# A change to a kernel

A Trainium2 kernel in raw Bass. Each change is traced through the code before it is run; then its result is given, and at the end why.

## The inputs

From the reference program:

~~~python
kernel_name = 'mk_decoder_postln_d1_seqx_r4_b64eb7'
~~~

The reference program's inputs, by name, type and shape:

~~~text
x: float32 [16, 256, 256]
ctx_1024: float32 [16, 256, 256]
L0_attn_w_qkv: float32 [768, 256]
L0_attn_w_out: float32 [256, 256]
L0_xattn_wq_w: float32 [256, 256]
L0_xattn_wq_b: float32 [256]
L0_xattn_wk_w: float32 [256, 256]
L0_xattn_wk_b: float32 [256]
L0_xattn_wv_w: float32 [256, 256]
L0_xattn_wv_b: float32 [256]
L0_ffn_router_prob: float32 [4, 512, 4]
L0_ffn_norm_w: float32 [256]
L0_ffn_norm_b: float32 [256]
L0_ffn_q_w: float32 [256, 256]
L0_ffn_q_b: float32 [256]
L0_ffn_k_w: float32 [256, 256]
L0_ffn_k_b: float32 [256]
L0_ffn_v_w: float32 [256, 256]
L0_ffn_v_b: float32 [256]
L0_ffn_o_w: float32 [256, 256]
L0_ffn_o_b: float32 [256]
~~~

## The kernel

This version passes the check below. Parts that the changes do not touch are left out, as marked.

~~~python
from contextlib import ExitStack
import concourse.bass as bass
from concourse import mybir
F32 = mybir.dt.float32
BF16 = mybir.dt.bfloat16
ALU = mybir.AluOpType
ACT = mybir.ActivationFunctionType
AX = mybir.AxisListType
NB, S, D = 16, 256, 256
P = 128
H1, D1 = 16, D // 16
H3, D3 = 8, D // 8
PREFIX = 16
EPS = 1e-5
NEG = -1.0e30
STACK_ROWS = (((0, 3, 1), (3, 5, 1), (5, 6, 1)), ((1, 6, 2), (2, 5, 2), (0, 1, 1)))
MROW = 96
NESTED = ((128, 0, 0, 128), (64, 0, 128, 192), (32, 0, 192, 256), (128, 1, 0, 64))
NESTED_OUT = ((0, 128, 0, 0, 128), (0, 64, 0, 128, 256), (0, 64, 1, 0, 64), (64, 128, 1, 0, 32))
Q3_USED = (256, 192, 128, 128, 64, 64, 64, 64)
ROWS3 = 4
T3_COLS = tuple(Q3_USED[u] + Q3_USED[ROWS3 + u] for u in range(ROWS3))
def rows3(u):
    return slice(D3 * u, D3 * u + D3)
def place3(h):
    m, u = h // ROWS3, h % ROWS3
    return u, (0 if m == 0 else Q3_USED[u])
LAG = {"P": 0, "A": 1, "B": 2, "C1": 2, "C": 3}
CONST_COLS = {}
# ... lines 30 to 34 left out
CONST_W = _at
def build(nc, xT, x, ctxT, consts, w1_qkvT, w1_oT, w2_qT, w2_kT, w2_vT, b2, bv2, w3_qT, w3_kT, w3_vT,
          w3_oT, b3, bv3, bo3, out):
    with ExitStack() as ctx:
        def sb(name, shape, dt=F32):
            return ctx.enter_context(nc.sbuf_tensor(name, shape, dt))
        def psum(name, shape):
            return ctx.enter_context(nc.psum_tensor(name, shape, F32))
        def sem(name):
            return ctx.enter_context(nc.semaphore(name))
        stacks1_dram = nc.dram_tensor("stacks1_dram", [2, 6, D, S], BF16, kind="Internal").ap()
        W1 = sb("W1", [P, 2, 3 * D])
        W1o = sb("W1o", [P, 2, D])
        W2q, W2k, W2v = sb("W2q", [P, 2, D]), sb("W2k", [P, 2, D]), sb("W2v", [P, 2, D])
        W3q, W3k, W3v, W3o = (sb(n, [P, 2, D]) for n in ("W3q", "W3k", "W3v", "W3o"))
        B2 = sb("B2", [P, 2, 2])
        B2v = sb("B2v", [P, D])
        B3 = sb("B3", [P, 4, 2])
        B3v = sb("B3v", [P, D])
        B3o = sb("B3o", [P, 2, D])
        CST = sb("CST", [P, CONST_W])
        ident = CST[:, CONST_COLS["ident"][0]:CONST_COLS["ident"][1]]
        identb = sb("identb", [P, P], BF16)
        MASKS = {"mask_q0": ("causal",) * 4, "mask_k0": ("bandT",) * 2}
# ... lines 59 to 63 left out
        XT = sb("XT", [P, 2, S])
        XR = sb("XR", [P, 2, D])
# ... lines 66 to 79 left out
        CT = sb("CT", [P, 2, S])
# ... lines 81 to 87 left out
        XN = sb("XN", [P, 2, S])
# ... lines 89 to 106 left out
        acc = psum("acc", [P, 2, 2, S])
# ... lines 108 to 116 left out
        proj2, attn2 = sem("proj2"), sem("attn2")
        proj3, scores3, mrows3, scoresT3, pv3, attn3 = (
            sem(n) for n in ("proj3", "scores3", "mrows3", "scoresT3", "pv3", "attn3"))
        high1, mid1, exp1 = sem("high1"), sem("mid1"), sem("exp1")
        act2, pT2 = sem("act2"), sem("pT2")
        v1_ready, v2_ready, xn_ready = sem("v1_ready"), sem("v2_ready"), sem("xn_ready")
        v3_plain, v3_ready = sem("v3_plain"), sem("v3_ready")
        x1_ready, x2_ready, z2_ready, out_ready = (
            sem(n) for n in ("x1_ready", "x2_ready", "z2_ready", "out_ready"))
        qk3_ready, exp3 = sem("qk3_ready"), sem("exp3")
        low1, y3_ready, select1, x1b_ready = (
            sem(n) for n in ("low1", "y3_ready", "select1", "x1b_ready"))
        rstd_ready = {i: sem(f"rstd_ready{i}") for i in (0, 1, 3)}
        evac1, max1, msplit1, mcopy1, norm1, ln1 = (
            sem(n) for n in ("evac1", "max1", "msplit1", "mcopy1", "norm1", "ln1"))
        rec2, max2, ln2 = sem("rec2"), sem("max2"), sem("ln2")
        max3, msplit3, mcopy3, norm3, ln3 = (
            sem(n) for n in ("max3", "msplit3", "mcopy3", "norm3", "ln3"))
        N_EV1, N_QK3, N_ACT2, N_LN1, N_LN2, N_LN3 = 2, 4, 7, 8, 9, 10
        N_SC1, N_SC3, N_T1, N_T3 = 12, 5, 12, 6
        N_NORM1, N_SEL1 = 8, 8
        FILLS = {"A2_0": ("r0", "A", max1, N_SC1, N_SC1 - 1), "A2_1": ("r1", "A", max1, N_SC1, N_SC1),
                 "K2": ("m0", "B", act2, N_ACT2, 2), "V2": ("m1", "B", v2_ready, 1, 1),
                 "X1T": ("m0", "B", act2, N_ACT2, 3), "Q2": ("m0", "B", act2, N_ACT2, 5),
                 "Pq": ("a0", "P", evac1, N_EV1, 1), "S2": ("m0", "B", act2, N_ACT2, 7),
                 "C2_0": ("r0", "C", max3, N_SC3, N_SC3), "C2_1": ("r1", "C", max3, N_SC3, N_SC3),
                 "Pk": ("a1", "P", evac1, N_EV1, 2), "PT2": ("m0", "B", pT2, 1, 1),
                 "Y2": ("m0", "B", ln2, N_LN2, 2), "mT1": ("r0", "A", mcopy1, 2, 1),
                 "mT3": ("r1", "C", mcopy3, 1, 1), "Pv": ("m1", "P", v1_ready, 1, 1),
                 "C3_0": ("r0", "C", exp3, N_T3, N_T3), "C3_1": ("r1", "C", exp3, N_T3, N_T3),
                 "A3_2": ("r1", "A", exp1, N_T1, N_T1), "Z": ("m0", "C1", xn_ready, 4, 4),
                 "C4": ("m0", "C", ln3, N_LN3, 4), "C1q": ("m1", "C1", qk3_ready, N_QK3, 2),
                 "C1k": ("r0", "C1", qk3_ready, N_QK3, 4), "A4": ("m0", "A", ln1, N_LN1, 2),
                 "C1v": ("m1", "C1", v3_plain, 1, 1)}
        BANKS = {"m0": misc[:, 0, :], "m1": misc[:, 1, :], "r0": row_ps[:, 0, :], "r1": row_ps[:, 1, :],
                 "a0": acc[:, 0].rearrange("p i q -> p (i q)"), "a1": acc[:, 1].rearrange("p i q -> p (i q)"),
                 "c0": col_ps[:, 0, :], "c1": col_ps[:, 1, :]}
        ROW_BANKS3 = ("r0", "r1", "c0", "c1")
        COL_BANKS3 = ("c0", "c1", "r0", "r1")
        COL_BANKS1 = ("c0", "c1", "r1")
        def bank_of(fill):
            return BANKS[FILLS[fill][0]]
        def fixed(t):
            return type(t) is int
        def on(stage, t):
            return not fixed(t) or 0 <= t - LAG[stage] < NB
        def early(t):
            return fixed(t) and t == 1
        def wait(eng, s, n):
            if not fixed(n) or n > 0:
                eng.wait_ge(s, n)
        def bank_free(pe, t, fill):
            order = list(FILLS)
            n = order.index(fill)
            same = [m for m in range(len(order)) if FILLS[order[m]][0] == FILLS[fill][0]]
            if not fixed(t):
                m = same[same.index(n) - 1]
                _, stage, s, per, after = FILLS[order[m]]
                pe.wait_ge(s, (t - LAG[stage] - (0 if m < n else 1)) * per + after)
                return
            for m in same:
                _, stage, s, per, after = FILLS[order[m]]
                seq = min(t - LAG[stage] - (0 if m < n else 1), NB - 1)
                if seq >= 0:
                    pe.wait_ge(s, seq * per + after)
        def steps(eng, run):
            for t in range(4):
                run(t, t % 2)
            with eng.Fori(4, NB - 3, 2) as t:
                run(t, 0)
                run(t + 1, 1)
            for t in range(NB - 2, NB + LAG["C"]):
                run(t, t % 2)
        def wait_weights(eng, t):
            if fixed(t) and t == 1:
                eng.wait_ge(weights_in, 16 * 6)
            if fixed(t) and t == 2:
                eng.wait_ge(weights3_in, 16 * 10)
        block = ctx.enter_context(nc.Block())
        @block.sync
        def _(sp):
            n = 0
            def load(dst, src, landed):
                sp.dma_start(dst, src).then_inc(landed, 16)
            def load_weights(pairs, landed):
                for dst, src in pairs:
                    load(dst[:], src.rearrange("(k p) o -> p k o", p=P), landed)
            w1 = w1_qkvT.rearrange("(k p) o -> p k o", p=P)
            load(W1[:, :, 0:2 * D], w1[:, :, 0:2 * D], w1_in)
# ... lines 206 to 211 left out
            def load_weights3():
                load_weights(((W3q, w3_qT), (W3k, w3_kT), (W3v, w3_vT), (W3o, w3_oT)), weights3_in)
                load(B3[:], b3, weights3_in)
                load(B3v[:], bv3.partition_broadcast(P), weights3_in)
                sp.wait_ge(pool_ready, 8)
                for r0, r1, tile, f0, f1 in NESTED_OUT:
                    load(B3o[r0:r1, tile, f0:f1], bo3[f0:f1].partition_broadcast(r1 - r0), weights3_in)
            def run(t, odd):
                p, a, c = (t - LAG[x] for x in ("P", "A", "C"))
                def count(n):
                    return n if fixed(n) else sp.snap(n)
                def bounce_out(i, part, ready, n, wrote):
                    first, end, step = STACK_ROWS[i][part]
                    copies = len(range(first, end, step))
                    sp.wait_ge(ready, n)
                    sp.dma_start(stacks1_dram[i, first:end:step].rearrange("s (p m) t -> p s (m t)", p=P),
                                 parts1[:, i, part:part + 1, :, :].rearrange("p s m t -> p s (m t)")
                                 .broadcast_to([P, copies, 2 * S])).then_inc(wrote, 16)
                def stack(dst, i, wrote):
                    sp.wait_ge(wrote, count(48 * p + 48))
                    sp.dma_start(dst[0:MROW].rearrange("p h t -> p (h t)"), stacks1_dram[i].rearrange(
                        "s (d h) t -> (s d) (h t)", d=D1)).then_inc(stacks1_in, 16)
                def next_input():
                    sp.wait_ge(proj1, count(3 * p + 3))
                    sp.dma_start(XT[:], xT[:, :, bass.ds(count(p * S + S), S)]).then_inc(xT_in, 16)
                if on("A", t):
                    wait(sp, v2_ready, count(a))
                    wait(sp, ln1, count((a - 1) * N_LN1 + 2))
                    sp.dma_start(XR[:], x[:, bass.ds(count(a * 2), 2), :]).then_inc(x_in, 16)
                    sp.dma_start(CT[:], ctxT[:, :, bass.ds(count(a * S), S)]).then_inc(ctxT_in, 16)
                if on("P", t):
                    wait(sp, stacks1_in, count(32 * p))
                    bounce_out(0, 0, high1, count(2 * p + 1), q_out1)
                    bounce_out(0, 1, mid1, count(2 * p + 1), q_out1)
                    bounce_out(0, 2, low1, count(2 * p + 1), q_out1)
                    if not fixed(t) or t > 0:
                        stack(Q1[:, odd], 0, q_out1)
                    bounce_out(1, 0, high1, count(2 * p + 2), k_out1)
                    if fixed(t) and t == 0:
                        next_input()
                    bounce_out(1, 1, mid1, count(2 * p + 2), k_out1)
                    bounce_out(1, 2, low1, count(2 * p + 2), k_out1)
                    if fixed(t) and t == 0:
                        stack(Q1[:, odd], 0, q_out1)
                    elif not fixed(t) or t + 1 < NB:
                        next_input()
                    stack(K1[:, odd], 1, k_out1)
                if fixed(t) and t == 0:
                    load_weights3()
                if on("C", t):
                    sp.wait_ge(out_ready, count(2 * c + 2))
                    sp.dma_start(out[:, bass.ds(count(c * 2), 2), :], OUT[:]).then_inc(out_stored, 16)
            steps(sp, run)
            sp.wait_ge(out_stored, 16 * NB)
        @block.gpsimd
        def _(pool):
            nc.gpsimd.memset(V1[:], 1.0).then_inc(pool_ready, 1)
            for zeroed in (XN, OT3, nmax3, nmaxp3, B3o):
                nc.gpsimd.memset(zeroed[:], 0.0).then_inc(pool_ready, 1)
            nc.gpsimd.memset(ones32[:], 1.0).then_inc(pool_ready, 1)
            nc.gpsimd.memset(minus_half[:], -0.5).then_inc(pool_ready, 1)
            pool.wait_ge(pool_ready, 8)
            def select(t, g, block):
                a = t - LAG["A"]
                n = 2 * g + block
                pool.wait_ge(exp1, N_T1 * a + 3 * g + 2 + block)
                nc.gpsimd.tensor_tensor(pool_fence[:, n:n + 1], minus_half[:, 0:1], minus_half[:, 0:1], ALU.add)
                if block == 0:
                    p = PT1[:, g, 0:2, :].rearrange("p f (u w q) -> p (f u) w q", u=2, w=2)[:, :, 0, :]
                else:
                    p = PT1[:, g, 2, :].rearrange("p (u q) -> p u q", u=4)
                nc.gpsimd.affine_select(p, p, [[0, 4], [1, P]], ALU.is_ge, fill_zero, base=0,
                                        channel_multiplier=-1).then_inc(select1, 1)
            fill_zero = pool.to_reg(0.0)
            def low_part(rest, parts, mid, low, i, n):
                pool.wait_ge(mid, n)
                nc.gpsimd.tensor_tensor(parts[:, i, 2, :, :].rearrange("p m t -> p (m t)"), rest[:, i, :],
                                        parts[:, i, 1, :, :].rearrange("p m t -> p (m t)"),
                                        ALU.subtract).then_inc(low, 1)
            def root(i, ready, n, seq, norms=1):
                pool.wait_ge(ready, n)
                nc.gpsimd.tensor_tensor(rstd[:, i:i + norms, :], vare[:, i:i + norms, :],
                                        minus_half[:, 0:2 * norms].rearrange("p (n q) -> p n q", q=2), ALU.pow)\
                    .then_inc(rstd_ready[i], 1)
                pool.wait_ge(rstd_ready[i], 2 * seq + 1)
                nc.gpsimd.tensor_tensor(shift[:, i:i + norms, :], rstd[:, i:i + norms, :],
                                        nmean[:, i:i + 1, :].broadcast_to([P, norms, 2]), ALU.mult)\
                    .then_inc(rstd_ready[i], 1)
            def run(t, odd):
                wait_weights(pool, t)
                p, a, b, c1, c = (t - LAG[x] for x in ("P", "A", "B", "C1", "C"))
                if on("B", t):
                    root(0, ln1, N_LN1 * b + N_LN1, b)
                    pool.wait_ge(x1_ready, 2 * b + 2)
                    nc.gpsimd.tensor_tensor(X1b[:], X1[:], B2v[:].unsqueeze(1).broadcast_to([P, 2, D]), ALU.add)\
                        .then_inc(x1b_ready, 1)
                if on("C", t):
                    pool.wait_ge(v3_plain, c + 1)
                    nc.gpsimd.tensor_tensor(V3[:], V3_plain[:], B3v[:].unsqueeze(1).broadcast_to([P, 2, D]), ALU.add)\
                        .then_inc(v3_ready, 1)
                if on("P", t):
                    for i in range(2):
                        low_part(rest1, parts1, mid1, low1, i, 2 * p + i + 1)
                if on("B", t):
                    root(1, ln2, N_LN2 * b + N_LN2, b, norms=2)
                for g in range(4):
                    for block in range(2):
                        if on("A", t):
                            select(t, g, block)
                if on("C", t):
                    root(3, ln3, N_LN3 * c + N_LN3, c)
                if on("C1", t):
                    pool.wait_ge(x2_ready, 2 * c1 + 2)
                    if on("C", t):
                        pool.wait_ge(out_ready, 2 * c + 2)
                    nc.gpsimd.tensor_tensor(Y3[:], X2x2[:], B3o[:], ALU.add).then_inc(y3_ready, 1)
            steps(pool, run)
        @block.scalar
        def _(act):
            def mid_part(rest, parts, evac, n, mid, i):
                act.wait_ge(evac, n)
                nc.scalar.activation(parts[:, i, 1, :, :].rearrange("p m t -> p (m t)"), rest[:, i, :],
                                     ACT.Copy).then_inc(mid, 1)
            def norm_end(i, y, dst, seq, ready, root=None):
                act.wait_ge(rstd_ready[i if root is None else root], 2 * seq + 2)
                for q in range(2):
                    nc.scalar.activation(dst[:, q, :], y[:, q, :], ACT.Identity, bias=shift[:, i, q:q + 1],
                                         scale=rstd[:, i, q:q + 1]).then_inc(ready, 1)
            def biased(dst, i, fill):
                for m in range(2):
                    nc.scalar.activation(dst[:, m, :], bank_of(fill)[:, m * S:m * S + S],
                                         ACT.Identity, bias=B2[:, i, m:m + 1]).then_inc(act2, 1)
            def high_part(t, i, fill):
                act.wait_ge(proj1, 3 * t + 1 + i)
                wait(act, (q_out1, k_out1)[i], 48 * t)
                nc.scalar.activation(parts1[:, i, 0, :, :].rearrange("p m t -> p (m t)"), bank_of(fill),
                                     ACT.Copy).then_inc(high1, 1)
            def copy_V1(t, odd):
                act.wait_ge(proj1, 3 * t + 3)
                if fixed(t):
                    act.wait_ge(pool_ready, 1)
                wait(act, pv1, 4 * (t - LAG["A"]))
                nc.scalar.activation(V1[:, odd].rearrange("p k h e -> p (k h) e")[:, :, 0:D1],
                                     bank_of("Pv").rearrange("p (m d) -> p m d", d=D1),
                                     ACT.Copy).then_inc(v1_ready, 1)
            def run(t, odd):
                wait_weights(act, t)
                b = t - LAG["B"]
                if on("B", t):
# ... lines 361 to 363 left out
                    act.wait_ge(proj2, 5 * b + 2)
                    nc.scalar.activation(V2[:].rearrange("p m f -> p (m f)"), bank_of("V2"),
                                         ACT.Copy).then_inc(v2_ready, 1)
                    act.wait_ge(proj2, 5 * b + 3)
                    nc.scalar.activation(X1T[:].rearrange("p m t -> p (m t)"), bank_of("X1T"),
                                         ACT.Copy).then_inc(act2, 1)
                    act.wait_ge(proj2, 5 * b + 4)
# ... lines 371 to 374 left out
                if on("B", t):
                    act.wait_ge(max2, 3 * b + 3)
                    for q, (lo, hi) in enumerate(((0, 128), (128, 384))):
                        nc.scalar.activation(P2[:].rearrange("p c k -> p (c k)")[:, lo:hi],
                                             bank_of("S2")[:, lo:hi], ACT.Exp,
                                             bias=bias2[:, q:q + 1], scale=1.0 / 16.0,
                                             accum_out=sum2[:, q:q + 1]).then_inc(act2, 1)
                if on("P", t):
                    high_part(t, 1, "Pk")
                if on("B", t):
                    act.wait_ge(attn2, 2 * b + 1)
                    nc.scalar.activation(PT2[:].rearrange("p c k -> p (c k)"), bank_of("PT2")[:, 0:384],
                                         ACT.Copy).then_inc(pT2, 1)
                a, c = t - LAG["A"], t - LAG["C"]
                if on("P", t):
                    mid_part(rest1, parts1, evac1, N_EV1 * t + 2, mid1, 1)
                for k in range(2):
                    if on("C", t):
# ... lines 393 to 397 left out
                        nc.scalar.activation(PT3[:, k, 2:4, 0:T3_COLS[2]], row_ps[:, :, 0:T3_COLS[2]], ACT.Exp,
                                             scale=1.0 / 16.0).then_inc(exp3, 1)
                    if on("P", t) and k == 0:
                        copy_V1(t, odd)
                    if on("B", t) and k == 1:
                        norm_end(2, Y2, Z2, b, z2_ready, root=1)
                for j in range(N_T1):
                    if on("A", t):
# ... lines 406 to 408 left out
                        nc.scalar.activation(PT1[:, j // 3, j % 3, :], BANKS[COL_BANKS1[j % 3]], ACT.Exp,
                                             scale=0.25).then_inc(exp1, 1)
                    if on("B", t) and j == 5:
                        norm_end(1, Y2, X2x2, b, x2_ready)
                if on("C1", t):
                    c1 = t - LAG["C1"]
                    for i in range(2):
                        act.wait_ge(proj3, 4 * c1 + 2 + i)
                        for m in range(2):
                            nc.scalar.activation((Q3, K3)[i][:, m, :], bank_of(("C1q", "C1k")[i])[:, m * S:m * S + S],
                                                 ACT.Identity, bias=B3[:, 2 + i, m:m + 1]).then_inc(qk3_ready, 1)
                if on("C", t):
                    wait(act, out_stored, 16 * c)
                    norm_end(3, Y3, OUT, c, out_ready)
                if on("C1", t):
                    act.wait_ge(proj3, 4 * c1 + 4)
                    nc.scalar.activation(V3_plain[:].rearrange("p m f -> p (m f)"), bank_of("C1v"),
                                         ACT.Copy).then_inc(v3_plain, 1)
            steps(act, run)
        @block.vector
        def _(dve):
# ... lines 430 to 432 left out
            def prepare_constants():
                nc.vector.tensor_copy(identb[:], ident).then_inc(const_ready, 1)
                for n, blocks in MASKS.items():
                    for i, block_mask in enumerate(blocks):
                        nc.vector.tensor_copy(masks[n][:, i * P:i * P + P], cst(block_mask)).then_inc(const_ready, 1)
                dve.wait_ge(low1, 2)
                for i in range(2):
                    nc.vector.tensor_copy(K1[MROW:P, i, :, :], cst("pick1", MROW, P).unsqueeze(2).broadcast_to([32, H1, S]))\
                        .then_inc(const_ready, 1)
                nc.vector.tensor_copy(pick3[:], cst("pick3").unsqueeze(2).broadcast_to([P, H3, P]))\
                    .then_inc(const_ready, 1)
            def norm_stats(i, y, s):
                for q in range(2):
                    nc.vector.bn_stats(stats[:, i, q, :], y[:, q, :]).then_inc(s, 1)
            def norm_aggregate(i, s, n):
                dve.wait_ge(s, n + 2)
                nc.vector.memset(fence[:, N_SC1 + i:N_SC1 + i + 1], 0.0)
                for q in range(2):
                    nc.vector.bn_aggr(mv[:, i, q, :], stats[:, i, q, :]).then_inc(s, 1)
            def norm_moments(i, s, n):
                dve.wait_ge(s, n + 4)
                nc.vector.tensor_scalar(vare[:, i, :], mv[:, i, :, 1], EPS, None, ALU.add).then_inc(s, 1)
                nc.vector.tensor_scalar(nmean[:, i, :], mv[:, i, :, 0], -1.0, None, ALU.mult).then_inc(s, 1)
            def norm_moments_twice(i, s, n):
                dve.wait_ge(s, n + 4)
                var = mv[:, i, :, 1]
                nc.vector.tensor_scalar(vare[:, i, :], var, EPS, 0.25, ALU.add, ALU.mult).then_inc(s, 1)
                nc.vector.tensor_scalar(vare[:, i + 1, :], var, 1.0 + EPS, EPS * EPS, ALU.mult, ALU.add).then_inc(s, 1)
                nc.vector.tensor_scalar(nmean[:, i, :], mv[:, i, :, 0], -1.0, None, ALU.mult).then_inc(s, 1)
            def norm(i, y, s, base, n):
                norm_stats(i, y, s)
                norm_aggregate(i, s, base + n)
                norm_moments(i, s, base + n)
            def split_max(nmax, nmaxp, heads, maxes, n_max, split, base):
                dve.wait_ge(maxes, n_max)
                nc.vector.tensor_copy(nmaxp[:, :, 0:heads], nmax[:]).then_inc(split, 1)
                dve.wait_ge(split, base + 1)
                nc.vector.tensor_tensor(nmaxp[:, :, heads:2 * heads], nmax[:], nmaxp[:, :, 0:heads],
                                        ALU.subtract).then_inc(split, 1)
            def maxima3_first(c, us):
                for u in us:
                    dve.wait_ge(scores3, N_SC3 * c + u + 1)
                    nc.vector.tensor_reduce(nmax3[:, 0].rearrange("p (m u) -> p m u", m=2)[:, :, u],
                                            BANKS[ROW_BANKS3[u]].rearrange("p (m k) -> p m k", m=2),
                                            AX.X, ALU.max, negate=True).then_inc(max3, 1)
            def maxima3_last(c):
                dve.wait_ge(scores3, N_SC3 * c + N_SC3)
                nc.vector.tensor_reduce(nmax3[:, 1, 0:2], row_ps[:, :, 0:S], AX.X, ALU.max, negate=True)\
                    .then_inc(max3, 1)
            def split_max3(c):
                each = nmax3[:].unsqueeze(2).broadcast_to([P, 2, ROWS3, H3])
                dve.wait_ge(max3, N_SC3 * c + N_SC3)
                nc.vector.tensor_copy(nmaxp3[:, :, :, 0:H3], each).then_inc(msplit3, 1)
                dve.wait_ge(msplit3, 2 * c + 1)
                nc.vector.tensor_tensor(nmaxp3[:, :, :, H3:2 * H3], each, nmaxp3[:, :, :, 0:H3],
                                        ALU.subtract).then_inc(msplit3, 1)
            def copy_max3(c):
                dve.wait_ge(mrows3, c + 1)
                nc.vector.tensor_copy(mrow3[:], bank_of("mT3").bitcast(BF16)[:, 0:S]).then_inc(mcopy3, 1)
            def copy_max(mrow, fill, ready, n, copied):
                dve.wait_ge(ready, n)
                nc.vector.tensor_copy(mrow[MROW:P, :], bank_of(fill)[MROW:P, :].bitcast(BF16)[:, 0:S])\
                    .then_inc(copied, 1)
            def spread_max(mrow, dst, heads, copied, n):
                dve.wait_ge(copied, n)
                nc.vector.tensor_copy(dst, mrow[MROW:P, :].unsqueeze(1).broadcast_to([32, heads, S]))\
                    .then_inc(copied, 1)
            def row_maxima(j, heads, dst, scores, n, done):
                dve.wait_ge(scores, n)
                nc.vector.tensor_reduce(dst, row_ps[:, j % 2, :].rearrange("p (h k) -> p h k", h=heads),
                                        AX.X, ALU.max, negate=True).then_inc(done, 1)
            def masked_maxima(j, nmax, scores, n):
                dve.wait_ge(scores, n)
                nc.vector.memset(fence[:, j:j + 1], 0.0)
                for u in range(2):
                    h = 2 * (j - 4) + u
                    last = nc.vector.tensor_tensor_reduce(
                        unused[:, h, :], row_ps[:, j % 2, u * S:u * S + S], mask_last[:], -1.0, 3.0e38,
                        ALU.add, ALU.min, nmax[:, 1, h:h + 1])
                last.then_inc(max1, 1)
            def rest1_of(t, i, fill):
                dve.wait_ge(high1, 2 * t + i + 1)
                nc.vector.tensor_tensor(rest1[:, i, :], bank_of(fill), parts1[:, i, 0, :, :].rearrange(
                    "p m t -> p (m t)"), ALU.subtract).then_inc(evac1, 1)
            def divide1(a, half):
                done = N_NORM1 * a + 4 * half
                dve.wait_ge(pv1, 4 * a + 2 * half + 2)
                nc.vector.transpose(OS1[:, half].rearrange("p w b e -> p (w b e)"),
                                    acc[:, half].rearrange("p w q -> p (w q)")).then_inc(norm1, 1)
                dve.wait_ge(norm1, done + 1)
                nc.vector.reciprocal(rsum1[:, half], OS1[:, half, :, :, D1]).then_inc(norm1, 1)
                dve.wait_ge(norm1, done + 2)
                nc.vector.tensor_tensor(ON1[:, half].rearrange("p b w d -> p w b d"), OS1[:, half, :, :, 0:D1],
                                        rsum1[:, half].unsqueeze(3).broadcast_to([P, 2, S // 32, D1]),
                                        ALU.mult).then_inc(norm1, 1)
                dve.wait_ge(norm1, done + 3)
                nc.vector.transpose(OT1[:, half, :], ON1[:, half].rearrange("p b w d -> p (b w d)"))\
                    .then_inc(norm1, 1)
            def divide3(c):
                dve.wait_ge(pv3, c + 1)
                for half, n in ((0, 0), (1, 6)):
                    places = [x for x in NESTED if x[1] == half]
                    for rows, k, t0, t1 in places:
                        nc.vector.reciprocal(rsum3[0:rows, k, t0:t1], acc[0:rows, k, 1, t0:t1]).then_inc(norm3, 1)
                    dve.wait_ge(norm3, 8 * c + n + len(places))
                    for rows, k, t0, t1 in places:
                        nc.vector.tensor_tensor(OT3[0:rows, k, t0:t1], acc[0:rows, k, 0, t0:t1],
                                                rsum3[0:rows, k, t0:t1], ALU.mult).then_inc(norm3, 1)
            def run(t, odd):
                wait_weights(dve, t)
                if fixed(t) and t == 1:
                    dve.wait_ge(pool_ready, 8)
                    prepare_constants()
                    rest1_of(t, 0, "Pq")
                    rest1_of(t, 1, "Pk")
                a, b, c1, c = (t - LAG[x] for x in ("A", "B", "C1", "C"))
                for j in range(N_SC1):
                    if on("A", t) and j < 4:
                        row_maxima(j, 4, nmax1[:, 0, 4 * j:4 * j + 4], scores1, N_SC1 * a + j + 1, max1)
                    elif on("A", t):
                        masked_maxima(j, nmax1, scores1, N_SC1 * a + j + 1)
                    if on("B", t) and j == 0:
                        dve.wait_ge(ln1, N_LN1 * b + 2)
                        norm_stats(0, Y1, ln1)
                    if on("B", t) and j == 1:
                        norm_aggregate(0, ln1, N_LN1 * b + 2)
                    if on("B", t) and j == 2:
                        norm_moments(0, ln1, N_LN1 * b + 2)
                if on("A", t):
                    split_max(nmax1, nmaxp1, H1, max1, N_SC1 * a + N_SC1, msplit1, 2 * a)
                if on("P", t) and not early(t):
                    rest1_of(t, 0, "Pq")
                if on("C", t):
                    maxima3_first(c, (0, 1))
                if on("B", t):
                    dve.wait_ge(proj2, 5 * b + 5)
                    for q, (lo, hi) in enumerate(((0, 128), (128, 384))):
                        nc.vector.tensor_reduce(nmax2[:, q:q + 1], bank_of("S2")[:, lo:hi], AX.X, ALU.max,
                                                negate=True).then_inc(max2, 1)
                    dve.wait_ge(max2, 3 * b + 2)
                    nc.vector.tensor_scalar(bias2[:], nmax2[:], 1.0 / 16.0, None, ALU.mult).then_inc(max2, 1)
                if on("C", t):
                    maxima3_first(c, (2, 3))
                    maxima3_last(c)
                    split_max3(c)
                if on("A", t):
                    copy_max(mrow1, "mT1", mrows1, a + 1, mcopy1)
                if on("C", t):
                    copy_max3(c)
                if on("P", t) and not early(t):
                    rest1_of(t, 1, "Pk")
                if on("A", t):
                    spread_max(mrow1, Q1[MROW:P, 1 - odd, :, :], H1, mcopy1, 2 * a + 1)
                if on("B", t):
                    dve.wait_ge(act2, N_ACT2 * b + 7)
                    nc.vector.reciprocal(rsum2[:], sum2[:]).then_inc(rec2, 1)
                    dve.wait_ge(rec2, b + 1)
                    dve.wait_ge(attn2, 2 * b + 2)
                    dve.wait_ge(x1b_ready, b + 1)
                    wait(dve, z2_ready, 2 * b)
                    wait(dve, x2_ready, 2 * b)
                    for q in range(2):
                        nc.vector.scalar_tensor_tensor(out=Y2[:, q, :], in0=bank_of("Y2")[:, q * D:q * D + D],
                                                       scalar=rsum2[:, q:q + 1], in1=X1b[:, q, :],
                                                       op0=ALU.mult, op1=ALU.add).then_inc(ln2, 1)
                    dve.wait_ge(ln2, N_LN2 * b + 2)
                    norm_stats(1, Y2, ln2)
                    norm_aggregate(1, ln2, N_LN2 * b + 2)
                    norm_moments_twice(1, ln2, N_LN2 * b + 2)
                if on("C", t):
                    divide3(c)
                if on("C1", t):
                    dve.wait_ge(proj3, 4 * c1 + 1)
                    for rows, k, t0, t1 in NESTED:
                        nc.vector.tensor_scalar(XN[0:rows, k, t0:t1], bank_of("Z")[0:rows, k * S + t0:k * S + t1],
                                                B3[0:rows, 0, k:k + 1], B3[0:rows, 1, k:k + 1],
                                                ALU.mult, ALU.add).then_inc(xn_ready, 1)
                if on("C", t):
                    dve.wait_ge(attn3, c + 1)
                    dve.wait_ge(y3_ready, c + 1)
                    for r0, r1, tile, f0, f1 in NESTED_OUT:
                        nc.vector.tensor_tensor(Y3[r0:r1, tile, f0:f1], bank_of("C4")[r0:r1, tile * D + f0:tile * D + f1],
                                                Y3[r0:r1, tile, f0:f1], ALU.add).then_inc(ln3, 1)
                    dve.wait_ge(ln3, N_LN3 * c + 4)
                    norm(3, Y3, ln3, N_LN3 * c, 4)
                if on("A", t):
                    divide1(a, 0)
                    divide1(a, 1)
                    dve.wait_ge(attn1, a + 1)
                    dve.wait_ge(x_in, 16 * a + 16)
                    for q in range(2):
                        nc.vector.tensor_tensor(Y1[:, q, :], bank_of("A4")[:, q * D:q * D + D], XR[:, q, :],
                                                ALU.add).then_inc(ln1, 1)
            steps(dve, run)
        @block.tensor
        def _(pe):
            mm = nc.tensor.matmul
            def tokens_by_feature(fill, w, xt, i, cols=S):
                m, k = i // 2, i % 2
                n = S if k == 0 else cols
                return mm(bank_of(fill)[:, m * S:m * S + n], w[:, k, m * P:m * P + P], xt[:, k, 0:n],
                          start=(k == 0), stop=(k == 1), skip_group_check=True)
            def features_by_token(fill, w, xt, q, parts=range(2)):
                for k in parts:
                    last = mm(bank_of(fill)[:, q * D:q * D + D], xt[:, k, q * P:q * P + P], w[:, k, 0:D],
                              start=(k == 0), stop=(k == 1))
                return last
            def turn(fill, src):
                for k in range(2):
                    for q in range(2):
                        last = nc.tensor.transpose(bank_of(fill)[:, k * S + q * P:k * S + q * P + P],
                                                   src[:, q, k * P:k * P + P], ident)
                return last
            def project(t, fill, ready, n, w, xt, i, done):
                if i == 0:
                    pe.wait_ge(ready, n)
                    bank_free(pe, t, fill)
                last = tokens_by_feature(fill, w, xt, i)
                if i == 3:
                    last.then_inc(done, 1)
            def Z(t):
                c = t - LAG["C1"]
                pe.wait_ge(z2_ready, 2 * c + 2)
                bank_free(pe, t, "Z")
                turn("Z", Z2).then_inc(proj3, 1)
            def C1_qk(t, fill, w):
                c = t - LAG["C1"]
                pe.wait_ge(xn_ready, 4 * c + 4)
                bank_free(pe, t, fill)
                for i in range(4):
                    last = tokens_by_feature(fill, w, XN, i, P)
                last.then_inc(proj3, 1)
            def C1_v(t):
                bank_free(pe, t, "C1v")
                bank = bank_of("C1v")
                mm(bank[:, 0:D], XN[:, 0, 0:P], W3v[:, 0, :], start=True, stop=False)
                mm(bank[:, 0:D], XN[:, 1, 0:P], W3v[:, 1, :], start=False, stop=True)
                mm(bank[:, D:2 * D], XN[:, 0, P:S], W3v[:, 0, :], start=True, stop=True).then_inc(proj3, 1)
            def A2_scores(t, j, q1, k1):
                a = t - LAG["A"]
# ... lines 673 to 690 left out
                last.then_inc(scores1, 1)
            def keep_busy(n, bank):
                for _ in range(n):
                    mm(BANKS[bank], idle_work[:, 0:P], idle_work[:], start=True, stop=True)
            def C2_first(t):
# ... lines 696 to 698 left out
                bank_free(pe, t, "C2_1")
                if fixed(t):
                    wait(pe, exp1, N_T1 * (min(t - LAG["A"], NB)))
                else:
                    pe.wait_ge(exp1, N_T1 * (t - LAG["A"]))
# ... lines 704 to 709 left out
            def C2_last(t):
                c = t - LAG["C"]
                pe.wait_ge(max3, N_SC3 * c + 2)
                for u in range(2):
                    last = mm(row_ps[:, u, 0:S], Q3[rows3(u), 0, P:S], K3[rows3(u), 0, :], start=True, stop=True)
                last.then_inc(scores3, 1)
            def turn_max(t, stage, fill, split, nmaxp, ready):
                bank_free(pe, t, fill)
                pe.wait_ge(split, 2 * (t - LAG[stage]) + 2)
                rows = bank_of(fill)[MROW:P, :].bitcast(BF16)
                for q in range(2):
                    last = nc.tensor.transpose(rows[:, q * P:q * P + P], nmaxp[:, q, :], identb[:])
                last.then_inc(ready, 1)
            def turn_max3(t):
                bank_free(pe, t, "mT3")
                pe.wait_ge(msplit3, 2 * (t - LAG["C"]) + 2)
                rows = bank_of("mT3").bitcast(BF16)
                for q in range(2):
                    last = nc.tensor.transpose(rows[:, q * P:q * P + P],
                                               nmaxp3[:, q].rearrange("p u e -> p (u e)"), identb[:])
                last.then_inc(mrows3, 1)
            def turn_X1(t):
                pe.wait_ge(x1_ready, 2 * (t - LAG["B"]) + 2)
                bank_free(pe, t, "X1T")
                turn("X1T", X1).then_inc(proj2, 1)
            def S2(t):
                pe.wait_ge(act2, N_ACT2 * (t - LAG["B"]) + 5)
                bank_free(pe, t, "S2")
                bank = bank_of("S2")
                mm(bank[:, 0:P], identb[:], masks["mask_q0"][:, 0:P], start=True, stop=False)
                for k in range(2):
# ... lines 741 to 747 left out
            def V2_projection(t, i):
                if i == 0:
                    bank_free(pe, t, "V2")
                last = features_by_token("V2", W2v, CT, i // 2, (i % 2,))
                if i == 3:
                    last.then_inc(proj2, 1)
            def turn_P2(t):
                pe.wait_ge(act2, N_ACT2 * (t - LAG["B"]) + 7)
                bank_free(pe, t, "PT2")
                for i in range(3):
                    last = nc.tensor.transpose(bank_of("PT2")[:, i * P:i * P + P], P2[:, i, :], ident)
                last.then_inc(attn2, 1)
            def Y2_product(t):
                b = t - LAG["B"]
                pe.wait_ge(pT2, b + 1)
                pe.wait_ge(v2_ready, b + 1)
                bank_free(pe, t, "Y2")
                bank = bank_of("Y2")
                mm(bank[:, 0:D], PT2[:, 0, :], V2[:, 0, :], start=True, stop=True)
                mm(bank[:, D:2 * D], PT2[:, 1, :], V2[:, 0, :], start=True, stop=False)
                mm(bank[:, D:2 * D], PT2[:, 2, :], V2[:, 1, :], start=False, stop=True).then_inc(attn2, 1)
            def C3_scores(t, k):
# ... lines 770 to 781 left out
                for h, u, col in heads:
                    last = mm(BANKS[COL_BANKS3[u]][:, col:col + Q3_USED[h]], pick3[rows3(u), h, :],
                              mrow3[rows3(u), 0:Q3_USED[h]], start=False, stop=(h >= ROWS3), skip_group_check=True)
                    if h >= ROWS3 and u != 2:
                        last.then_inc(scoresT3, 1)
            def C3_products(t, k):
                c = t - LAG["C"]
                if k == 0:
                    pe.wait_ge(v3_ready, c + 1)
                    if fixed(t):
                        pe.wait_ge(evac1, N_EV1 * min(t + 1, NB))
                        pe.wait_ge(norm1, N_NORM1 * min(t - LAG["A"], NB))
                        wait(pe, norm3, 8 * c)
                    else:
# ... lines 796 to 809 left out
            def A3_scores(t, g, f, q1, k1):
                a = t - LAG["A"]
                bank = BANKS[COL_BANKS1[f]]
                if g == 0 and f == 0:
                    pe.wait_ge(mcopy1, 2 * a + 2)
                if g > 0:
# ... lines 816 to 818 left out
                else:
                    if not fixed(t) or t >= LAG["C"]:
                        pe.wait_ge(exp3, N_T3 * (t - LAG["C"]) + 4 + f)
                    if fixed(a):
                        wait(pe, exp1, N_T1 * a)
                if f < 2:
# ... lines 825 to 836 left out
            def A3_products(t, g, v1):
# ... lines 838 to 841 left out
                if g == 0:
                    pe.wait_ge(v1_ready, a + 1)
                    if fixed(t):
                        wait(pe, norm1, N_NORM1 * a)
                        pe.wait_ge(evac1, N_EV1 * min(t + 1, NB))
                if even and (not fixed(t) or t >= LAG["C"]):
                    pe.wait_ge(norm3, 8 * (t - LAG["C"]) + (6 if g == 0 else 8))
                pe.wait_ge(select1, N_SEL1 * a + 2 * g + 1)
# ... lines 850 to 854 left out
                for u in range(4):
                    last = mm(bank[32 * u:32 * u + 32, P:S], v1[:, 1, 4 * g + u, :],
                              p[:, 2, u * P:u * P + P], start=False, stop=not even, skip_group_check=True)
                last.then_inc(pv1, 1)
            def P_v(t, i):
                if i == 0:
                    if fixed(t) and t == 0:
                        pe.wait_ge(w1v_in, 16)
                    bank_free(pe, t, "Pv")
                last = features_by_token("Pv", W1[:, :, 2 * D:3 * D], XT, i // 2, (i % 2,))
                if i == 3:
                    last.then_inc(proj1, 1)
            def A4(t, half):
                pe.wait_ge(norm1, N_NORM1 * (t - LAG["A"]) + (4, 8)[half])
                if half == 0:
                    bank_free(pe, t, "A4")
                for q in range(2):
                    last = mm(bank_of("A4")[:, q * D:q * D + D], OT1[:, half, q * P:q * P + P], W1o[:, half, :],
                              start=(half == 0 and q == 0), stop=(half == 1), skip_group_check=True)
                if half == 1:
                    last.then_inc(attn1, 1)
            def C4(t):
                pe.wait_ge(norm3, 8 * (t - LAG["C"]) + 8)
                bank_free(pe, t, "C4")
                bank = bank_of("C4")
                mm(bank[:, 0:D], OT3[:, 0, 0:P], W3o[:, 0, :], start=True, stop=False)
                mm(bank[:, 0:D], OT3[:, 1, 0:P], W3o[:, 1, :], start=False, stop=True)
                mm(bank[:, D:D + P], OT3[:, 0, P:S], W3o[:, 0, 0:P], start=True, stop=True).then_inc(attn3, 1)
            def run(t, odd):
                b = t - LAG["B"]
                q1, k1, v1 = Q1[:, 1 - odd], K1[:, 1 - odd], V1[:, 1 - odd]
                def Pq(i, first=False):
                    if on("P", t) and early(t) == first:
                        project(t, "Pq", xT_in, 16 * t + 16, W1[:, :, 0:D], XT, i, proj1)
                def Pk(i, first=False):
                    if on("P", t) and early(t) == first:
                        project(t, "Pk", xT_in, 16 * t + 16, W1[:, :, D:2 * D], XT, i, proj1)
                def Pv(i, first=False):
                    if on("P", t) and early(t) == first:
                        P_v(t, i)
                last_one, second_last = fixed(t) and t == NB + LAG["C"] - 1, fixed(t) and t == NB + LAG["C"] - 2
                if early(t):
                    keep_busy(12, "c1")
                    for projection in (Pq, Pk, Pv):
                        for i in range(4):
# ... lines 900 to 903 left out
                def K2_(i):
                    if on("B", t):
                        project(t, "K2", ctxT_in, 16 * b + 16, W2k, CT, i, proj2)
                def Q2_(i):
                    if on("B", t):
                        project(t, "Q2", act2, N_ACT2 * b + 3, W2q, X1T, i, proj2)
                def scores(g, f):
                    if on("A", t):
                        A3_scores(t, g, f, q1, k1)
                def products(g):
                    if on("A", t):
                        A3_products(t, g, v1)
                for j in range(N_SC1):
                    if on("A", t):
                        A2_scores(t, j, q1, k1)
                    if 1 <= j <= 3:
                        for i in ((0, 1), (2,), (3,))[j - 1]:
                            K2_(i)
                    if 4 <= j <= 7 and on("B", t):
                        V2_projection(t, j - 4)
                    if j == 7 and on("B", t):
                        turn_X1(t)
                    if j in (8, 9):
# ... lines 927 to 937 left out
                Pk(1)
                if last_one:
                    pe.wait_ge(v3_plain, NB)
                    keep_busy(4, "m1")
                if on("C", t):
                    C2_last(t)
                Pk(2)
                Pk(3)
                if second_last:
                    pe.wait_ge(v2_ready, NB)
                    keep_busy(4, "m1")
                if on("B", t):
                    turn_P2(t)
                if early(t):
                    keep_busy(4, "c1")
                if on("A", t):
                    turn_max(t, "A", "mT1", msplit1, nmaxp1, mrows1)
                Pv(0)
                if last_one:
                    keep_busy(5, "m1")
                if on("C", t):
                    turn_max3(t)
                if on("B", t):
                    Y2_product(t)
                if last_one:
                    keep_busy(2, "m1")
                if on("C", t):
                    C3_scores(t, 0)
                Pv(1)
                Pv(2)
                Pv(3)
                if last_one or second_last:
                    keep_busy(3, "m1")
                if early(t):
                    keep_busy(5, "c1")
                if on("C", t):
                    C3_scores(t, 1)
                    C3_products(t, 0)
                scores(0, 0)
                scores(0, 1)
                if on("C", t):
                    C3_products(t, 1)
                scores(0, 2)
                if on("C1", t):
                    Z(t)
                scores(1, 0)
                scores(1, 1)
                scores(1, 2)
                scores(2, 0)
                scores(2, 1)
                products(0)
                scores(2, 2)
                if last_one or second_last:
                    keep_busy(10, "m1")
                if on("C", t):
                    C4(t)
                scores(3, 0)
                scores(3, 1)
                products(1)
                scores(3, 2)
                products(2)
                if on("C1", t):
                    C1_qk(t, "C1q", W3q)
                products(3)
                if on("C1", t):
                    C1_qk(t, "C1k", W3k)
                if on("A", t):
                    A4(t, 0)
                if early(t):
                    pe.wait_ge(v1_ready, 2)
                    keep_busy(3, "m1")
                if on("A", t):
                    A4(t, 1)
                if on("C1", t):
                    C1_v(t)
            pe.wait_ge(idle_ready, 1)
            keep_busy(8, "c1")
            pe.wait_ge(w1_in, 16)
            steps(pe, run)
def layer_constants():
    import numpy as np
    c = np.zeros((P, CONST_W), np.float32)
    def put(name, a, rows=slice(None)):
        c[rows, CONST_COLS[name][0]:CONST_COLS[name][1]] = a
    i, j = np.arange(P)[:, None], np.arange(P)[None, :]
    causal = np.where(j <= i, 0.0, NEG)
    band = np.where((j > i) | (j < PREFIX), 0.0, NEG)
    put("ident", np.eye(P))
    put("causal", causal)
    put("band", band)
    put("bandT", band.T)
    for name, heads in (("pick1", H1), ("pick3", H3)):
        pick = np.zeros((32, heads))
        for h in range(heads):
            pick[[h, heads + h], h] = 1.0
        put(name, np.tile(pick, (P // 32, 1)))
    return c
def kernel(**inputs):
    import numpy as np
    import concourse.bacc as bacc
    from concourse.bass_utils import run_bass_kernel_spmd
    g = {k: np.asarray(v) for k, v in inputs.items()}
    nc = bacc.Bacc("TRN2", target_bir_lowering=False, num_devices=1)
    def by_feature(a):
        return a.reshape(NB * S, 2, P).transpose(2, 1, 0)
    def by_token(a):
        return a.reshape(NB * 2, P, D).transpose(1, 0, 2)
    def halves(*vs):
        return np.stack([v.reshape(2, P) for v in vs]).transpose(2, 0, 1)
    w_out = g["L0_attn_w_out"].T.reshape(2, 2, 4, D1, D).transpose(0, 2, 1, 3, 4).reshape(D, D)
    qkv = g["L0_attn_w_qkv"].reshape(3, D, D)
    dim_major = qkv[0:2].reshape(2, H1, D1, D).transpose(0, 2, 1, 3).reshape(2, P, 2, D).transpose(0, 2, 1, 3).reshape(2, D, D)
    w_qkv = np.concatenate([dim_major, qkv[2:3]]).reshape(3 * D, D)
    arrays = {
        "xT": by_feature(g["x"]), "x": by_token(g["x"]), "ctxT": by_feature(g["ctx_1024"]),
        "consts": layer_constants(),
# ... lines 1054 to 1062 left out
    args = [nc.dram_tensor(f"in_{k}", v.shape, mybir.dt.from_np(v.dtype), kind="ExternalInput").ap()
            for k, v in arrays.items()]
    out = nc.dram_tensor("out", (P, NB * 2, D), F32, kind="ExternalOutput").ap()
    build(nc, *args, out)
    r = run_bass_kernel_spmd(nc, [{f"in_{k}": v for k, v in arrays.items()}], core_ids=[0])
    got = np.asarray(r.results[0]["out"])
    return got.transpose(1, 0, 2).reshape(NB, S, D)
~~~

## The check

Each version is built for the chip and then run in the instruction-level simulator with its race detector on. The run must end, and the outputs must be finite and agree with the reference within bounds. A version can fail by a data race, a semaphore race, a deadlock, NaN or inf, wrong values, a read of memory that it has not written, or a refusal by the build. The simulator fills memory that was never written with NaN and refuses most reads of bytes that still belong to an earlier tile.

## Change 1, to the kernel above

~~~diff
--- before.py
+++ after.py
@@ -160,6 +160,8 @@
             return type(t) is int
         def on(stage, t):
             return not fixed(t) or 0 <= t - LAG[stage] < NB
+        def draining(t):
+            return fixed(t) and t - LAG["A"] >= NB
         def early(t):
             return fixed(t) and t == 1
         def wait(eng, s, n):
@@ -538,6 +540,12 @@
                     for rows, k, t0, t1 in places:
                         nc.vector.tensor_tensor(OT3[0:rows, k, t0:t1], acc[0:rows, k, 0, t0:t1],
                                                 rsum3[0:rows, k, t0:t1], ALU.mult).then_inc(norm3, 1)
+            def norm_XN(c1):
+                dve.wait_ge(proj3, 4 * c1 + 1)
+                for rows, k, t0, t1 in NESTED:
+                    nc.vector.tensor_scalar(XN[0:rows, k, t0:t1], bank_of("Z")[0:rows, k * S + t0:k * S + t1],
+                                            B3[0:rows, 0, k:k + 1], B3[0:rows, 1, k:k + 1],
+                                            ALU.mult, ALU.add).then_inc(xn_ready, 1)
             def run(t, odd):
                 wait_weights(dve, t)
                 if fixed(t) and t == 1:
@@ -599,14 +607,12 @@
                     norm_stats(1, Y2, ln2)
                     norm_aggregate(1, ln2, N_LN2 * b + 2)
                     norm_moments_twice(1, ln2, N_LN2 * b + 2)
+                if on("C1", t) and draining(t):
+                    norm_XN(c1)
                 if on("C", t):
                     divide3(c)
-                if on("C1", t):
-                    dve.wait_ge(proj3, 4 * c1 + 1)
-                    for rows, k, t0, t1 in NESTED:
-                        nc.vector.tensor_scalar(XN[0:rows, k, t0:t1], bank_of("Z")[0:rows, k * S + t0:k * S + t1],
-                                                B3[0:rows, 0, k:k + 1], B3[0:rows, 1, k:k + 1],
-                                                ALU.mult, ALU.add).then_inc(xn_ready, 1)
+                if on("C1", t) and not draining(t):
+                    norm_XN(c1)
                 if on("C", t):
                     dve.wait_ge(attn3, c + 1)
                     dve.wait_ge(y3_ready, c + 1)
@@ -980,6 +986,11 @@
                 scores(0, 2)
                 if on("C1", t):
                     Z(t)
+                if on("C1", t) and draining(t):
+                    keep_busy(4, "a1")
+                    C1_qk(t, "C1q", W3q)
+                    C1_qk(t, "C1k", W3k)
+                    C1_v(t)
                 scores(1, 0)
                 scores(1, 1)
                 scores(1, 2)
@@ -987,7 +998,7 @@
                 scores(2, 1)
                 products(0)
                 scores(2, 2)
-                if last_one or second_last:
+                if last_one:
                     keep_busy(10, "m1")
                 if on("C", t):
                     C4(t)
@@ -996,10 +1007,10 @@
                 products(1)
                 scores(3, 2)
                 products(2)
-                if on("C1", t):
+                if on("C1", t) and not draining(t):
                     C1_qk(t, "C1q", W3q)
                 products(3)
-                if on("C1", t):
+                if on("C1", t) and not draining(t):
                     C1_qk(t, "C1k", W3k)
                 if on("A", t):
                     A4(t, 0)
@@ -1008,7 +1019,7 @@
                     keep_busy(3, "m1")
                 if on("A", t):
                     A4(t, 1)
-                if on("C1", t):
+                if on("C1", t) and not draining(t):
                     C1_v(t)
             pe.wait_ge(idle_ready, 1)
             keep_busy(8, "c1")
~~~

### Trace

1. The hunks in order.
 - New helper `draining(t)`: true for a fixed `t` with `t - 1 >= 16`.
 - New function `norm_XN(c1)` on the Vector queue: waits `proj3`, reads bank m0 (fill Z), writes `XN`, increments `xn_ready`.
 - Vector `run`: the XN work goes before `divide3(c)` when draining and stays after it otherwise.
 - Tensor `run`: after `Z(t)`, when draining, `keep_busy(4, "a1")`, then C1q (bank m1), C1k (bank r0), C1v (bank m1).
 - `keep_busy(10, "m1")` now runs for `last_one` only.
 - The old places of C1q, C1k and C1v are guarded by `not draining(t)`.

2. Which iterations change. `steps` runs fixed t = 0..3, a loop for 4..13, then fixed t = 14..18. `draining` holds at 17 and 18. `on("C1", t)` needs t - 2 in 0..15, so t = 17 is its last. At t = 0, 4 or 13 (register or fixed) the helper is false and the order is the old one. Only t = 17 changes: c1 = 15, c = 14, b = 15, with stages A and P off. This is also `second_last`, since 16 + 3 - 2 = 17.

3. Does `norm_XN(15)` ahead of `divide3(14)` deadlock? Vector waits for `proj3 >= 61`, which Z(15) gives on the Tensor queue. Ahead of Z stand the C3 scores and products for c = 14. The printed waits of `C3_products` are `v3_ready >= 15`, `evac1 >= 32`, `norm1 >= 128` and `norm3 >= 112`. The last is 8*14, reached by `divide3(13)` at t = 16. None needs `divide3(14)`. Part of `C3_products` is left out and is not guessed at.

4. Z's own waits at t = 17. `z2_ready >= 32` comes from the Scalar `norm_end(2, ...)`, fed by `ln2`, whose increments Vector makes before the moved call. `bank_free` on m0 asks for `act2 >= 112`, `pT2 >= 16`, `ln2 >= 152`, `xn_ready >= 60` (seq 14), `ln3 >= 134` (seq 13) and `ln1 >= 122`. The value 134 is 13*10 + 4, from t = 16. All are reached without `divide3(14)`, so no cycle appears.

5. Is `XN` overwritten while C1(14) still reads it? C1_v(14) was issued at t = 16, before Z(15). The Trainium skill's TensorE page says matmuls start and complete in program order, so `proj3 >= 61` covers those reads. Closed by `dve.wait_ge(proj3, 4 * c1 + 1)`.

6. Moved C1q. It waits `xn_ready >= 64`, given by four tensor_scalar operations with one increment each. Bank m1 asks for `v2_ready >= 16`, `v1_ready >= 16`, `qk3_ready >= 58` and `v3_plain >= 15`. All are reached by earlier work. Scalar then waits `proj3 >= 62` before overwriting `Q3`; the C2 and C3 reads of `Q3` for c = 14 precede that increment on the Tensor queue.

7. Moved C1k in r0. It asks for `max1 >= 191`, `max3 >= 75`, `mcopy1 >= 31`, `exp3 >= 90` and `qk3_ready >= 60`. `exp3 >= 90` is 6*14 + 6, all exponentials of c = 14, which Scalar issues in its k loop before its C1 block. Closed by the C3_0 entry in `FILLS`.

8. Moved C1v in m1 asks for `qk3_ready >= 62`, which Scalar gives after `proj3 >= 62`. `proj3` still rises as Z 61, q 62, k 63, v 64, so the waits `4 * c1 + 2 + i` and `4 * c1 + 4` meet the same producers. The `V3_plain` overwrite for 15 follows Pool's read for 14: `v3_ready >= 15` is awaited by `C3_products` before proj3 can reach 64. C4(14) then waits `norm3 >= 120`, from `divide3(14)`; Vector gets there once Z is done. No hang.

9. The added `keep_busy(4, "a1")`. It runs `mm(BANKS[bank], idle_work[:, 0:P], idle_work[:], start=True, stop=True)` four times, with `"a1": acc[:, 1].rearrange("p i q -> p (i q)")`. That output is `acc[:, 1]`, 2*256 fp32 columns, one full 2 KiB bank. Who owns those bytes then? `divide3(14)` waits `pv3 >= 15` and reads, for NESTED entry (128, 1, 0, 64), `acc[0:128, 1, 1, 0:64]` in the reciprocal and `acc[0:128, 1, 0, 0:64]` in the multiply. So the attention products for c = 14 lie live in a1 from `C3_products` until those reads.

10. Is there an order between the reads and the idle matmuls? The Tensor queue at t = 17 is: C3 products 14, Z(15) (`proj3` 61), four matmuls into a1, then `pe.wait_ge(xn_ready, 64)`. Between Z and the idle matmuls there is no wait. `scores(...)` calls are empty since stage A is off. Z's waits reach only `norm3`-free counts (step 4), and the first later wait covering `divide3(14)` is `pe.wait_ge(norm3, 120)` in C4, after the writes.

11. The other side. Vector issues `norm_XN(15)`, released by `proj3 >= 61`, and only then `divide3(14)`, whose sole semaphore ahead of the a1 reads is `pv3 >= 15` plus `norm3 >= 8*14 + 3` from its own half 0. Neither is raised by the idle matmuls. Thus the Tensor writes and the Vector reads are unordered in both directions. The moved `norm_XN` even makes the harmful order likely: the reads cannot begin before Z has completed, which is when the idle matmuls run.

12. Consequence. With `start=True` each idle matmul replaces the data of the full bank, so the numerators and sums of c = 14 for tile k = 1 can be replaced. The PSUM page of the Trainium skill also says a TensorE write and a VectorE read of one bank and quadrant at once are a collision. Either timing leaves the accesses without order.

13. The dropped `keep_busy(10, "m1")` at t = 17 carried no wait and wrote bytes nobody read. The C1 results now in m1 would have been hit by it, so the drop is consistent. At t = 18 its ten matmuls write m1 after the `v3_plain >= 16` wait earlier in that iteration; Scalar's read of C1v(15) is covered by it.

14. Ranking. Deadlock closes in steps 3, 4 and 8, and the semaphore counts stay single-producer and in order. The one fault is the unordered overwrite of `acc[:, 1]` at t = 17, present on every schedule; wrong values for item 14 may follow it. The forecast is a data race between the idle matmuls on a1 and the reads of `divide3(14)`.

Verdict before the run: it fails with a data race (chance of passing: 4 in 100).

### Result

The version failed with a data race.

~~~text
PsumBankConflict: PSUM bank conflict (core 0): DVE READ(acc) and the earlier PE WRITE(acc) both use PSUM bank 5, partitions 0-31, and nothing orders them: the earlier instruction is PE instruction #3918 and engine DVE is only synchronized with PE instructions through #3914.
Prior Instruction I-6706 :  PE Matmult out=[dt.float32@acc_set+512:[[1024, 128], [1, 512]]] in=[dt.bfloat16@idle_work_set:[[512, 128], [1, 512]], dt.bfloat16@idle_work_set:[[512, 128], [1, 128]]] start_tensor_calc=True stop_tensor_calc=True tile_size=(128, 128) tile_position=(0, 0) 
Current Instruction I-3185 : DVE Reciprocal out=[dt.float32@rsum3_set+256:[[512, 128], [1, 64]]] in=[dt.float32@acc_set+768:[[1024, 128], [1, 64]]]  update:S[norm3]++1
~~~

## Trying a fix

Steps 9 to 11 found it: PE Matmult I-6706, #3918, is an idle matmul on `acc_set+512`; DVE Reciprocal I-3185 reads `acc_set+768`. DVE's synchronization reaches only #3914. The idle matmuls need a dead bank; m1 is free since `pe.wait_ge(v2_ready, NB)`.

~~~diff
--- before.py
+++ after.py
@@ -988,5 +988,5 @@
                     Z(t)
                 if on("C1", t) and draining(t):
-                    keep_busy(4, "a1")
+                    keep_busy(4, "m1")
                     C1_qk(t, "C1q", W3q)
                     C1_qk(t, "C1k", W3k)
~~~

At t = 17, V2(15) was the last live fill of m1, and the Tensor queue has already waited for v2_ready 16. Pv is off, and C1q follows the idle matmuls in the same queue with a fresh start, so a1 stays untouched and m1 loses nothing. No count changes. The remaining risk is a fault of the moved C1 work that the conflict hid, perhaps in left-out lines; the printed waits cover its banks and operands. Chance of passing: 93 in 100.

The patched version passed the check.

The run confirms that m1 can take the four idle matmuls and that the moved C1 work completes with agreeing outputs. It does not show what a chip would do, as the patched version was not run on one. The patch cures the fault: it adds no wait and keeps the four matmuls and the reordering, so no part of the change is given up.

## Why change 1 failed

The rule that decides the case is in the message: two engines using one PSUM bank and partitions need an order.

Before the change a1 had one. Idle work at t = 17 went to m1, and the next Tensor write to a1, `C3_products` at t = 18, comes after `wait(pe, norm3, 8 * c)` with c = 15, the 120 that `divide3(14)` completes.

A chip could be harmed (not run): `start=True` overwrites the numerators and sums if the matmuls come before the reads.

The trace in hindsight. The forecast was right. Steps 9 to 11 decided it.

Step 4 is false in one number: "`ln2 >= 152`". `N_LN2` is 9, so the Y2 entry gives 15*9 + 2 = 137. Vector reaches it before the moved call, so the step's conclusion stands.

Step 11 is incomplete in "sole semaphore ahead of the a1 reads": the a1 multiply also waits `norm3 >= 119`, its own reciprocal's count. That gives no order against the idle matmuls.

Steps 3 and 9 rest partly on `C3_products`, whose body is partly left out. The patched version settles the deadlock doubts of steps 3, 4 and 8 in the simulator, since it keeps the moved work.

To carry over. When idle matmuls are added or pipeline work is moved ahead of a reader, check that no other engine still has to read or write the filler's PSUM bank, and name the wait on the Tensor queue that covers the last such access.
